# A change to a kernel

A Trainium2 kernel in raw Bass. Each change is traced through the code before it is run; then its result is given, and at the end why.

## The inputs

From the reference program:

~~~python
kernel_name = 'mk_xattn_seq_d2_seqx_r8_737aa5'
~~~

The reference program's inputs, by name, type and shape:

~~~text
x: float32 [16, 128, 256]
ctx_2048: float32 [16, 128, 256]
mask_Bx1xSxS2_ff0: float32 [16, 1, 128, 128]
L0_xattn_Wq: float32 [256, 256]
L0_xattn_bq: float32 [256]
L0_xattn_Wk: float32 [256, 64]
L0_xattn_bk: float32 [64]
L0_xattn_Wv: float32 [256, 64]
L0_xattn_bv: float32 [64]
L0_xattn_Wo: float32 [256, 256]
L0_xattn_bo: float32 [256]
L0_xattn_gamma: float32 [256]
L0_xattn_beta: float32 [256]
L1_xattn_Wq: float32 [256, 256]
L1_xattn_bq: float32 [256]
L1_xattn_Wk: float32 [256, 64]
L1_xattn_bk: float32 [64]
L1_xattn_Wv: float32 [256, 64]
L1_xattn_bv: float32 [64]
L1_xattn_Wo: float32 [256, 256]
L1_xattn_bo: float32 [256]
L1_xattn_gamma: float32 [256]
L1_xattn_beta: float32 [256]
~~~

## The kernel

This version passes the check below. Lines that stand in the diff are not repeated here, as marked.

~~~python
from contextlib import ExitStack
import concourse.bass as bass
import numpy as np
from concourse import mybir
F32 = mybir.dt.float32
BF16 = mybir.dt.bfloat16
I32 = mybir.dt.int32
ALU = mybir.AluOpType
ACT = mybir.ActivationFunctionType
AX = mybir.AxisListType
P = 128
LAYERS, BATCH, L, S, D = 2, 16, 128, 128, 256
HEADS, KV, HD = 32, 8, 8
GROUP = HEADS // KV
KT = D // P
UNITS = LAYERS * BATCH
PARTS = 3
TERM_ROWS = PARTS * PARTS * HD
STACK_ROWS = TERM_ROWS + PARTS
RING = 4
HALF = KV // 2
KVD = KV * HD
# ... lines 23 to 44 stand in the diff
        def sem(name):
            return ctx.enter_context(nc.semaphore(name))
        def sems(name, count):
            return [sem(f"{name}{n}") for n in range(count)]
# ... lines 49 to 63 stand in the diff
        awake = sb("awake", [P, 4 * P], BF16)
        qT = sb("qT", [P, 2, KT * L], F32)
        kT = sb("kT", [P, 2, S], F32)
        q_rest = sb("q_rest", [P, 2, KT * L], F32)
        k_rest = sb("k_rest", [P, 2, S], F32)
        q_parts = sb("q_parts", [P, 2, PARTS, KT * L], BF16)
        k_parts = sb("k_parts", [P, 2, PARTS, S], BF16)
# ... lines 71 to 82 stand in the diff
        z = sb("z", [P, D], F32)
        stats = sb("stats", [P, 6], F32)
        mean_var = sb("mean_var", [P, 2], F32)
        var_eps = sb("var_eps", [P, 1], F32)
        minus_half = sb("minus_half", [P, 1], F32)
        rstd = sb("rstd", [P, 1], F32)
# ... lines 89 to 118 stand in the diff
        max_rows_loaded = sems("max_rows_loaded", 2)
        y_left = sems("y_left", 2)
        awake_set = sem("awake_set")
        ident_step = sem("ident_step")
        consts_set = sem("consts_set")
# ... lines 124 to 152 stand in the diff
        ln_step = sem("ln_step")
        yT_ready = sem("yT_ready")
        yT_copied = sem("yT_copied")
        def split(engine, f, rest, parts, step, done):
            engine.tensor_tensor(rest, f, parts[0], ALU.subtract).then_inc(step, 1)
            engine.tensor_tensor(parts[1], f, parts[0], ALU.subtract).then_inc(step, 1)
            engine.wait_ge(step, done + 2)
            engine.tensor_tensor(parts[2], rest, parts[1], ALU.subtract).then_inc(step, 1)
        def split_qk(engine, u):
            two = u % 2
            need(engine, qk_read, reads_before(u) + 4)
            split(engine, qT[:, two], q_rest[:, two], [q_parts[:, two, n] for n in range(PARTS)],
                  q_split[two], PARTS * (u // 2))
            if u < BATCH:
# ... lines 167 to 186 stand in the diff
                sp.dma_start(q_scratch[u].rearrange("a p n -> p a n"), q_parts[:, two]).then_inc(q_stored[two], 16)
                if u < BATCH:
                    sp.wait_ge(k_split[two], PARTS * (u // 2 + 1))
                    for part in range(PARTS):
                        sp.dma_start(k_scratch[u, :, :, part].rearrange("a d (h s) -> (a d) h s", h=KV),
                                     k_parts[:, two, part]).then_inc(k_stored[two], 16)
            def load_stacks(u):
                layer, b = place(u)
                slot, two = u % RING, u % 2
                need(sp, scoresT_ready, KV * (u - RING + 1))
                if u < RING:
                    sp.wait_ge(k_padded, 1)
                sp.wait_ge(q_stored[two], 16 * (u // 2 + 1))
                sp.dma_start(q_stack[0:TERM_ROWS, slot].rearrange("p h l -> p (h l)"),
                             q_scratch[u].rearrange("a (d h) n -> (a d) (h n)", d=HD).unsqueeze(1)
                             .broadcast_to([PARTS * HD, PARTS, HEADS * L])).then_inc(stacks_loaded[slot], 16)
                if layer == 0:
                    sp.wait_ge(k_stored[two], 16 * PARTS * (u // 2 + 1))
                sp.dma_start(k_stack[0:TERM_ROWS, slot].rearrange("p h l -> p (h l)"),
                             k_scratch[b, layer].rearrange("d a n -> (d a) n").partition_broadcast(PARTS)
                             ).then_inc(stacks_loaded[slot], 16)
# ... lines 208 to 217 stand in the diff
            for t in range(-AHEAD, UNITS + 5):
                if live(t - 1):
                    load_max_rows(t - 1)
                if BATCH <= t - 4 < UNITS:
                    store_y(t - 4)
                if live(t + 2):
# ... lines 224 to 242 stand in the diff
                sp.wait_ge(k_stored[two], 16 * PARTS * BATCH // 2)
        @block.gpsimd
        def _(pool):
            nc.gpsimd.memset(awake[:], 0.0).then_inc(awake_set, 1)
            nc.gpsimd.memset(identf[:], 0.0).then_inc(ident_step, 1)
# ... lines 248 to 258 stand in the diff
                    pool.wait_ge(consts_set, 1)
                done = LN_STEPS * u
                pool.wait_ge(norm_step, NORM_STEPS * (u + 1))
                nc.gpsimd.tensor_tensor(rstd[:], var_eps[:], minus_half[:], ALU.pow).then_inc(ln_step, 1)
                pool.wait_ge(ln_step, done + 1)
                nc.gpsimd.tensor_scalar(normed[:], z[:], mean_var[:, 0:1], rstd[:, 0:1],
                                        ALU.subtract, ALU.mult).then_inc(ln_step, 1)
                pool.wait_ge(ln_step, done + 2)
                nc.gpsimd.tensor_tensor(scaled[:], normed[:], rows_sb[:, layer, D:2 * D], ALU.mult).then_inc(ln_step, 1)
                if layer == 1:
                    need(pool, y_left[u % 2], 16 * ((u - BATCH) // 2))
                pool.wait_ge(ln_step, done + 3)
                nc.gpsimd.tensor_tensor(x_sb[:, b] if layer == 0 else y[:, u % 2], scaled[:],
                                        rows_sb[:, layer, 2 * D:3 * D], ALU.add).then_inc(ln_step, 1)
            def add_bo(u):
                layer, b = place(u)
                if u == 0:
                    pool.wait_ge(rows_loaded, 16)
                if layer == 0 and b % X_GROUP == 0:
                    pool.wait_ge(x_loaded[b // X_GROUP], 16)
                if layer == 1:
                    pool.wait_ge(ln_step, LN_STEPS * (b + 1))
                need(pool, norm_step, NORM_STEPS * (u - 1) + 1)
                nc.gpsimd.tensor_tensor(x_bo[:], x_sb[:, b], rows_sb[:, layer, 0:D], ALU.add).then_inc(x_bo_ready, 1)
            for t in range(-AHEAD, UNITS + 5):
                if live(t - 4):
# ... lines 285 to 299 stand in the diff
                    return
                u, kv = g // KV, g % KV
# ... lines 302 to 370 stand in the diff
                if not live(u):
                    return
                dve.wait_ge(scores_ready, KV * u + kv + 1)
# ... lines 374 to 401 stand in the diff
                need(dve, ln_step, LN_STEPS * (u - 1) + 2)
                nc.vector.tensor_tensor(z[:], proj_ps, x_bo[:], ALU.add).then_inc(norm_step, 1)
                dve.wait_ge(norm_step, NORM_STEPS * u + 1)
                nc.vector.bn_stats(stats[:], z[:]).then_inc(norm_step, 1)
            def variance(u):
                dve.wait_ge(norm_step, NORM_STEPS * u + 2)
                nc.vector.bn_aggr(mean_var[:], stats[:]).then_inc(norm_step, 1)
# ... lines 409 to 465 stand in the diff
            def scoresT(g, masked):
                if not live(g // KV):
# ... lines 468 to 475 stand in the diff
                                      start=True, stop=not masked)
                if masked:
                    mm = nc.tensor.matmul(t_bank[kv % 2][:].rearrange("p (g l) -> p g l", g=GROUP),
# ... lines 479 to 555 stand in the diff
                for k in range(KT):
                    mm = nc.tensor.matmul(proj_ps, attnT[:, k], wo_sb[:, layer, k], start=(k == 0), stop=(k == KT - 1))
                mm.then_inc(proj_ready, 1)
# ... lines 559 to 611 stand in the diff
                for t in range(UNITS + 4):
                    phase(t, True)
            with pe.Else():
                for t in range(UNITS + 4):
                    phase(t, False)
def kernel(**inputs):
    import concourse.bacc as bacc
# ... lines 619 to 638 stand in the diff
    nc = bacc.Bacc("TRN2", target_bir_lowering=False, num_devices=1)
    arrays = {name: np.ascontiguousarray(a) for name, a in arrays.items()}
    args = [nc.dram_tensor(name, a.shape, mybir.dt.from_np(a.dtype), kind="ExternalInput").ap()
            for name, a in arrays.items()]
    result = nc.dram_tensor("result", (BATCH, L, D), F32, kind="ExternalOutput").ap()
    cross_attention(nc, *args, result)
    done = run_bass_kernel_spmd(nc, [arrays], core_ids=[0])
    return done.results[0]["result"]
~~~

## The check

Each version is built for the chip and then run in the instruction-level simulator with its race detector on. The run must end, and the outputs must be finite and agree with the reference within bounds. A version can fail by a data race, a semaphore race, a deadlock, NaN or inf, wrong values, a read of memory that it has not written, or a refusal by the build. The simulator fills memory that was never written with NaN and refuses most reads of bytes that still belong to an earlier tile. The race detector takes semaphore waits and drains, with what follows from them, as order. Queue order serves between TensorE's matmuls and transposes, except in the row-tile case below; on another engine it does not order a compute instruction's write after an earlier compute instruction's read, whatever the distance. It also counts as data races, when nothing orders them, two engines on one PSUM bank and 32-partition quadrant, reads included; two matmuls from different row tiles of one tiling mode into one bank and quadrant; and two Pool instructions in which different Q7 cores both read or both write the same 16 partitions, the cores being counted from each operand's start partition. A wait on an engine's compute instruction covers its earlier compute instructions. Most reads of SBUF or PSUM bytes last written under another tensor's name are refused, padding included.

## Change 1, to the kernel above

~~~diff
--- before.py
+++ after.py
@@ -23,22 +23,28 @@
 SCALE = float(HD) ** -0.5
 EPS = 1e-6
 TWO_ONES = float(np.array([0x3F803F80], np.uint32).view(np.float32)[0])
-LAG = 14
+LAG = 15
 AHEAD = 3
 V_AHEAD = 1
 X_GROUP = 4
-MAXT_STEPS, NORM_STEPS, LN_STEPS = 4, 4, 4
-STACK_DMAS, INPUT_DMAS = 2, 2
+S_BANKS = 3
+INPUT_GROUPS = ((0, 1), (1, 2), (2, 4), (4, 8), (8, 12), (12, 16))
+MAXT_STEPS, FLIP_STEPS, NORM_STEPS, LN_STEPS = 3, 4, 4, 4
+STACK_DMAS = 2
+LEAD = KT * D
+VW = 4 * HD
 def live(u):
     return 0 <= u < UNITS
 def place(u):
     return u // BATCH, u % BATCH
 def reads_before(u):
     return 6 * min(u, BATCH) + 4 * max(u - BATCH, 0)
+def input_group(b):
+    return next(n for n, (first, end) in enumerate(INPUT_GROUPS) if first <= b < end)
 def need(engine, sem, count):
     if count > 0:
         engine.wait_ge(sem, count)
-def cross_attention(nc, x, xT, ctxT, mask, w_q, w_kv, w_o, b_q, b_k, rows, out):
+def cross_attention(nc, x, inputs, mask, lead, w_q1, w_kv, w_o, rows, out):
     with ExitStack() as ctx:
         def sb(name, shape, dt):
             return ctx.enter_context(nc.sbuf_tensor(name, shape, dt))
@@ -49,15 +55,13 @@
         q_scratch = nc.dram_tensor("q_scratch", (UNITS, PARTS, P, KT * L), BF16).ap()
         k_scratch = nc.dram_tensor("k_scratch", (BATCH, LAYERS, HD, PARTS, KV * S), BF16).ap()
         x_sb = sb("x_sb", [P, BATCH, D], F32)
-        xT_sb = sb("xT_sb", [P, KT, BATCH, L], F32)
-        ctx_sb = sb("ctx_sb", [P, RING, KT, S], F32)
+        in_sb = sb("in_sb", [P, BATCH, 2, KT, L], F32)
         mask_sb = sb("mask_sb", [P, BATCH, S], F32)
-        wq_sb = sb("wq_sb", [P, LAYERS, KT, D], F32)
+        lead_sb = sb("lead_sb", [P, LEAD + LAYERS * KT + 1], F32)
+        wq1_sb = sb("wq1_sb", [P, LEAD], F32)
         wkv_sb = sb("wkv_sb", [P, KT, 2, LAYERS * KVD], F32)
         wo_sb = sb("wo_sb", [P, LAYERS, KT, D], F32)
-        bq_sb = sb("bq_sb", [P, LAYERS, KT], F32)
-        bq_scaled = sb("bq_scaled", [P, LAYERS, KT], F32)
-        bk_sb = sb("bk_sb", [LAYERS * KVD, 1], F32)
+        bq_scaled = sb("bq_scaled", [P, LAYERS * KT], F32)
         bv_sb = sb("bv_sb", [P, LAYERS, KVD], F32)
         rows_sb = sb("rows_sb", [P, LAYERS, 3 * D], F32)
         identf = sb("identf", [P, P], F32)
@@ -71,12 +75,12 @@
         q_stack = sb("q_stack", [P, RING, HEADS, L], BF16)
         k_stack = sb("k_stack", [P, RING, KV, S], BF16)
         row_max = sb("row_max", [P, 2, HEADS], F32)
-        max_parts = sb("max_parts", [HEADS, 2, PARTS, L], BF16)
-        v_ones = sb("v_ones", [P, RING, KV, 32], F32)
-        v_later = sb("v_later", [P, BATCH, KV, 32], F32)
+        max_parts = sb("max_parts", [PARTS * HEADS, 2, L], BF16)
+        v_ones = sb("v_ones", [P, RING, KV * VW + 2 * HD], F32)
+        v_later = sb("v_later", [P, BATCH, KV * VW + 2 * HD], F32)
         probs = sb("probs", [P, 2, KV, GROUP * L], F32)
-        oT_sb = sb("oT_sb", [P, 2, GROUP * L], F32)
-        recip = sb("recip", [P, 2, 16], F32)
+        o_sb = sb("o_sb", [P, 16 * VW], F32)
+        recip = sb("recip", [P, HEADS], F32)
         attn = sb("attn", [P, D], F32)
         attnT = sb("attnT", [P, KT, L], F32)
         x_bo = sb("x_bo", [P, D], F32)
@@ -89,30 +93,30 @@
         normed = sb("normed", [P, D], F32)
         scaled = sb("scaled", [P, D], F32)
         y = sb("y", [P, 2, D], F32)
-        mask_top = sb("mask_top", [P, 1], F32)
-        mask_any = sb("mask_any", [P, 1], F32)
-        mask_flag = sb("mask_flag", [P, 1], I32)
+        mask_sum = sb("mask_sum", [P, HEADS], F32)
+        mask_any = sb("mask_any", [1, 1], F32)
+        mask_flag = sb("mask_flag", [1, 1], I32)
         def bank(name):
             return ctx.enter_context(nc.psum_tensor(name, [P, 512], F32))
-        s_bank = [bank("s_bank0"), bank("s_bank1")]
+        s_bank = [bank(f"s_bank{n}") for n in range(S_BANKS)]
         t_bank = [bank("t_bank0"), bank("t_bank1")]
         oT_bank = bank("oT_bank")
-        o_bank = bank("o_bank")
-        qk_bank = bank("qk_bank")
+        qkv_bank = bank("qkv_bank")
         misc_bank = bank("misc_bank")
         maxT_ps = misc_bank[0:HEADS, 0:L]
         rest_ps = misc_bank[0:HEADS, L:2 * L]
-        v_ps = misc_bank[:, 2 * L:3 * L]
         proj_ps = misc_bank[:, 0:D]
-        wq_loaded = sems("wq_loaded", LAYERS)
+        def project_bank(u):
+            return t_bank[u - 1] if u in (1, 2) else qkv_bank
+        lead_loaded = sem("lead_loaded")
+        wq1_loaded = sem("wq1_loaded")
         wkv_loaded = sem("wkv_loaded")
-        biases_loaded = sem("biases_loaded")
         bv_loaded = sem("bv_loaded")
         rows_loaded = sem("rows_loaded")
         wo_loaded = sem("wo_loaded")
         masks_loaded = sem("masks_loaded")
         x_loaded = sems("x_loaded", BATCH // X_GROUP)
-        inputs_loaded = sems("inputs_loaded", RING)
+        inputs_loaded = sems("inputs_loaded", len(INPUT_GROUPS))
         stacks_loaded = sems("stacks_loaded", RING)
         q_stored = sems("q_stored", 2)
         k_stored = sems("k_stored", 2)
@@ -124,29 +128,26 @@
         k_padded = sem("k_padded")
         v_padded = sem("v_padded")
         v_later_padded = sem("v_later_padded")
+        sum_cleared = sem("sum_cleared")
         bias_scaled = sem("bias_scaled")
-        top_found = sem("top_found")
+        sum_found = sem("sum_found")
+        sumT_ready = sem("sumT_ready")
         any_found = sem("any_found")
         flag_ready = sem("flag_ready")
-        qk_projected = sem("qk_projected")
+        qkv_projected = sem("qkv_projected")
         qk_read = sem("qk_read")
         q_split = sems("q_split", 2)
         k_split = sems("k_split", 2)
-        v_projected = sem("v_projected")
         v_ready = sem("v_ready")
         scores_ready = sem("scores_ready")
         max_done = sem("max_done")
         maxT_ready = sem("maxT_ready")
+        max_high = sem("max_high")
         maxT_step = sem("maxT_step")
         scoresT_ready = sem("scoresT_ready")
         exp_done = sem("exp_done")
         oT_ready = sem("oT_ready")
-        oT_copied = sem("oT_copied")
-        o_ready = sem("o_ready")
-        recip_done = sem("recip_done")
-        o_normed = sem("o_normed")
-        attnT_ready = sem("attnT_ready")
-        attnT_copied = sem("attnT_copied")
+        flip_step = sem("flip_step")
         proj_ready = sem("proj_ready")
         x_bo_ready = sem("x_bo_ready")
         norm_step = sem("norm_step")
@@ -167,20 +168,20 @@
                 need(engine, qk_read, reads_before(u + 1))
                 split(engine, kT[:, two], k_rest[:, two], [k_parts[:, two, n] for n in range(PARTS)],
                       k_split[two], PARTS * (u // 2))
+        def blocks_of(v):
+            return v[:, :, 0:KV * VW].rearrange("p r (h c) -> p r h c", c=VW)
         block = ctx.enter_context(nc.Block())
-        xT_d = xT.rearrange("(k p) b l -> p k b l", p=P)
         rows_d = rows.rearrange("(a n) -> a n", a=LAYERS)
-        def load_inputs(engine, b):
-            for to, from_ in ((xT_sb[:, :, b], xT_d[:, :, b]),
-                              (ctx_sb[:, b % RING], ctxT[b].rearrange("(k p) s -> p k s", p=P))):
-                engine.dma_start(to, from_).then_inc(inputs_loaded[b % RING], 16)
+        def load_inputs(engine, group):
+            first, end = INPUT_GROUPS[group]
+            engine.dma_start(in_sb[:, first:end].rearrange("p b a k l -> p (b a k l)"),
+                             inputs[:, first:end].rearrange("p b a k l -> p (b a k l)")).then_inc(inputs_loaded[group], 16)
         @block.sync
         def _(sp):
-            sp.dma_start(wq_sb[:, 0], w_q[0].rearrange("(k p) n -> p k n", p=P)).then_inc(wq_loaded[0], 16)
-            sp.dma_start(wkv_sb[:].rearrange("p k a n -> p k (a n)"),
-                         w_kv.rearrange("(k p) n -> p k n", p=P)).then_inc(wkv_loaded, 16)
-            load_inputs(sp, 1)
-            sp.dma_start(mask_sb[:], mask.rearrange("b o l s -> l (b o) s")).then_inc(masks_loaded, 16)
+            sp.dma_start(lead_sb[:], lead).then_inc(lead_loaded, 16)
+            sp.dma_start(wkv_sb[:].rearrange("p k a n -> p (k a n)"), w_kv).then_inc(wkv_loaded, 16)
+            sp.dma_start(mask_sb[:].rearrange("p b s -> p (b s)"), mask).then_inc(masks_loaded, 16)
+            load_inputs(sp, 2)
             def store_parts(u):
                 two = u % 2
                 sp.wait_ge(q_split[two], PARTS * (u // 2 + 1))
@@ -208,10 +209,8 @@
             def load_max_rows(u):
                 slot, two = u % RING, u % 2
                 need(sp, scoresT_ready, KV * (u - RING + 1))
-                for part, step in enumerate((1, 3, 4)):
-                    sp.wait_ge(maxT_step, MAXT_STEPS * u + step)
-                    sp.dma_start(q_stack[TERM_ROWS + part:TERM_ROWS + part + 1, slot],
-                                 max_parts[:, two, part]).then_inc(max_rows_loaded[two], 16)
+                sp.wait_ge(maxT_step, MAXT_STEPS * (u + 1))
+                sp.dma_start(q_stack[TERM_ROWS:STACK_ROWS, slot], max_parts[:, two]).then_inc(max_rows_loaded[two], 16)
             def store_y(u):
                 sp.wait_ge(ln_step, LN_STEPS * (u + 1))
                 sp.dma_start(out[u - BATCH], y[:, u % 2]).then_inc(y_left[u % 2], 16)
@@ -224,19 +223,17 @@
                     load_stacks(t + 2)
                 if live(t + AHEAD):
                     store_parts(t + AHEAD)
-                b = t + 5
-                if 2 <= b < BATCH:
-                    need(sp, v_projected, b - RING + 1)
-                    load_inputs(sp, b)
-                if t == -1:
+                if t in (-2, 2, 6):
+                    load_inputs(sp, 3 + (t + 2) // 4)
+                if t == 0:
                     sp.dma_start(rows_sb[:], rows_d[:, 0:3 * D].partition_broadcast(P)).then_inc(rows_loaded, 16)
-                if t >= 0 and t % X_GROUP == 0 and t < BATCH:
-                    sp.dma_start(x_sb[:, t:t + X_GROUP],
-                                 x[t:t + X_GROUP].rearrange("b l d -> l b d")).then_inc(x_loaded[t // X_GROUP], 16)
+                if t > 0 and t % X_GROUP == 1 and t < BATCH:
+                    sp.dma_start(x_sb[:, t - 1:t - 1 + X_GROUP],
+                                 x[t - 1:t - 1 + X_GROUP].rearrange("b l d -> l b d")).then_inc(x_loaded[t // X_GROUP], 16)
                 if t == 1:
-                    sp.dma_start(wo_sb[:], w_o.rearrange("a (k p) n -> p a k n", p=P)).then_inc(wo_loaded, 16)
-                if t == 2:
-                    sp.dma_start(wq_sb[:, 1], w_q[1].rearrange("(k p) n -> p k n", p=P)).then_inc(wq_loaded[1], 16)
+                    sp.dma_start(wo_sb[:].rearrange("p a k n -> p (a k n)"), w_o).then_inc(wo_loaded, 16)
+                if t == 3:
+                    sp.dma_start(wq1_sb[:], w_q1).then_inc(wq1_loaded, 16)
             for two in range(2):
                 sp.wait_ge(y_left[two], 16 * BATCH // 2)
                 sp.wait_ge(q_stored[two], 16 * UNITS // 2)
@@ -248,11 +245,11 @@
             pool.wait_ge(ident_step, 1)
             nc.gpsimd.affine_select(out=identf[:], in_=identf[:], compare_op=ALU.not_equal, fill=1.0, base=0,
                                     pattern=[[-1, P]], channel_multiplier=1).then_inc(ident_step, 1)
+            nc.gpsimd.memset(mask_sum[:], 0.0).then_inc(sum_cleared, 1)
             nc.gpsimd.memset(minus_half[:], -0.5).then_inc(consts_set, 1)
-            nc.gpsimd.memset(v_later[:], 1.0).then_inc(v_later_padded, 1)
-            def flags():
-                pool.wait_ge(top_found, 1)
-                nc.gpsimd.partition_all_reduce(mask_any[:], mask_top[:], P, bass.bass_isa.ReduceOp.max).then_inc(any_found, 1)
+            nc.gpsimd.memset(v_later[:], 0.0).then_inc(v_later_padded, 1)
+            pool.wait_ge(v_later_padded, 1)
+            nc.gpsimd.memset(blocks_of(v_later)[:, :, :, 3 * HD:4 * HD], 1.0).then_inc(v_later_padded, 1)
             def layer_norm(u):
                 layer, b = place(u)
                 if u == 0:
@@ -285,15 +282,12 @@
                     layer_norm(t - 4)
                 if live(t - 3):
                     add_bo(t - 3)
-                if 0 < t + AHEAD < UNITS:
+                if 2 <= t + AHEAD < UNITS:
                     split_qk(pool, t + AHEAD)
-                if t == -2:
-                    flags()
         @block.scalar
         def _(act):
             load_inputs(act, 0)
-            act.dma_start(bq_sb[:], b_q).then_inc(biases_loaded, 16)
-            act.dma_start(bk_sb[:], b_k).then_inc(biases_loaded, 16)
+            load_inputs(act, 1)
             act.dma_start(bv_sb[:], rows_d[:, 3 * D:3 * D + KVD].partition_broadcast(P)).then_inc(bv_loaded, 16)
             def exp(g):
                 if not live(g // KV):
@@ -302,69 +296,73 @@
                 act.wait_ge(scoresT_ready, g + 1)
                 need(act, oT_ready, 2 * (u - 2) + kv // HALF + 1)
                 nc.scalar.activation(probs[:, u % 2, kv], t_bank[kv % 2][:], ACT.Exp).then_inc(exp_done, 1)
-            def copy_oT(u, half):
-                act.wait_ge(oT_ready, 2 * u + half + 1)
-                need(act, o_ready, 2 * (u - 1) + half + 1)
-                nc.scalar.activation(oT_sb[:, half], oT_bank[:], ACT.Copy).then_inc(oT_copied, 1)
             def read_q(u, k):
                 layer, two = u // BATCH, u % 2
                 if k == 0:
-                    act.wait_ge(qk_projected, u + 1)
+                    act.wait_ge(qkv_projected, u + 1)
                     need(act, q_split[two], PARTS * (u // 2))
                     need(act, q_stored[two], 16 * (u // 2))
                 for q in (qT[:, two, k * L:(k + 1) * L], q_parts[:, two, 0, k * L:(k + 1) * L]):
-                    nc.scalar.activation(q, qk_bank[:, k * L:(k + 1) * L], ACT.Identity,
-                                         bias=bq_scaled[:, layer, k:k + 1], scale=SCALE).then_inc(qk_read, 1)
+                    nc.scalar.activation(q, project_bank(u)[:, k * L:(k + 1) * L], ACT.Identity,
+                                         bias=bq_scaled[:, layer * KT + k:layer * KT + k + 1],
+                                         scale=SCALE).then_inc(qk_read, 1)
             def read_k(u):
                 two = u % 2
                 need(act, k_split[two], PARTS * (u // 2))
                 need(act, k_stored[two], 16 * PARTS * (u // 2))
                 for k in (kT[:, two], k_parts[:, two, 0]):
-                    nc.scalar.activation(k, qk_bank[:, D:D + S], ACT.Identity, bias=bk_sb[:, 0:1]).then_inc(qk_read, 1)
-            def copy_attnT(u):
-                act.wait_ge(attnT_ready, u + 1)
-                need(act, proj_ready, u)
-                nc.scalar.activation(attnT[:], o_bank[:, 0:D].rearrange("p (k l) -> p k l", k=KT),
-                                     ACT.Copy).then_inc(attnT_copied, 1)
+                    nc.scalar.activation(k, project_bank(u)[:, D:D + S], ACT.Identity,
+                                         bias=lead_sb[:, LEAD + LAYERS * KT:]).then_inc(qk_read, 1)
+            def max_first(u):
+                act.wait_ge(maxT_ready, u + 1)
+                need(act, max_rows_loaded[u % 2], 16 * (u // 2))
+                nc.scalar.activation(max_parts[0:HEADS, u % 2], maxT_ps, ACT.Copy).then_inc(max_high, 1)
             def copy_yT(b):
                 act.wait_ge(yT_ready, b + 1)
-                nc.scalar.activation(xT_sb[:, :, b], qk_bank[:, 0:KT * L].rearrange("p (k l) -> p k l", k=KT),
+                nc.scalar.activation(in_sb[:, b, 0].rearrange("p k l -> p (k l)"), qkv_bank[:, 0:KT * L],
                                      ACT.Copy).then_inc(yT_copied, 1)
-            act.wait_ge(biases_loaded, 32)
-            nc.scalar.activation(bq_scaled[:], bq_sb[:], ACT.Copy, scale=SCALE).then_inc(bias_scaled, 1)
+            def sum_mask():
+                act.wait_ge(masks_loaded, 16)
+                act.wait_ge(sum_cleared, 1)
+                nc.scalar.activation(probs[:, 0, 0:KV // 2].rearrange("p h n -> p (h n)"),
+                                     mask_sb[:].rearrange("p b s -> p (b s)"), ACT.Abs,
+                                     accum_out=mask_sum[:, 0:1]).then_inc(sum_found, 1)
+            act.wait_ge(lead_loaded, 16)
+            nc.scalar.activation(bq_scaled[:], lead_sb[:, LEAD:LEAD + LAYERS * KT], ACT.Copy,
+                                 scale=SCALE).then_inc(bias_scaled, 1)
             act.wait_ge(bias_scaled, 1)
             for t in range(-AHEAD, UNITS + 5):
                 g = KV * t - LAG
                 exp(g)
-                if live(t - 3):
-                    copy_oT(t - 3, 1)
                 exp(g + 1)
+                if live(t - 1):
+                    max_first(t - 1)
+                exp(g + 2)
                 if live(t + AHEAD):
                     read_q(t + AHEAD, 0)
-                exp(g + 2)
+                exp(g + 3)
                 if live(t + AHEAD):
                     read_q(t + AHEAD, 1)
+                exp(g + 4)
                 if t + AHEAD < BATCH:
                     read_k(t + AHEAD)
-                exp(g + 3)
-                exp(g + 4)
-                if live(t - 3):
-                    copy_attnT(t - 3)
+                if t == -AHEAD:
+                    sum_mask()
+                    act.wait_ge(sum_found, 1)
                 exp(g + 5)
-                if live(t - 2):
-                    copy_oT(t - 2, 0)
+                exp(g + 6)
+                exp(g + 7)
                 if 0 <= t - 4 < BATCH:
                     copy_yT(t - 4)
-                exp(g + 6)
-                exp(g + 7)
         @block.vector
         def _(dve):
             nc.vector.memset(k_stack[64:96].rearrange("p r h l -> p (r h l)").bitcast(F32), TWO_ONES).then_inc(k_padded, 1)
-            nc.vector.memset(v_ones[:], 1.0).then_inc(v_padded, 1)
-            def flags():
-                dve.wait_ge(masks_loaded, 16)
-                nc.vector.tensor_reduce(mask_top[:], mask_sb[:], AX.XY, ALU.max,
-                                        apply_absolute_value=True).then_inc(top_found, 1)
+            nc.vector.memset(v_ones[:], 0.0).then_inc(v_padded, 1)
+            dve.wait_ge(v_padded, 1)
+            nc.vector.memset(blocks_of(v_ones)[:, :, :, 3 * HD:4 * HD], 1.0).then_inc(v_padded, 1)
+            def flag():
+                dve.wait_ge(sumT_ready, 1)
+                nc.vector.tensor_reduce(mask_any[:], misc_bank[0:1, 0:P], AX.X, ALU.max).then_inc(any_found, 1)
                 dve.wait_ge(any_found, 1)
                 nc.vector.tensor_scalar(mask_flag[:], mask_any[:], 0.0, None, ALU.not_equal).then_inc(flag_ready, 1)
             def maximum(u, kv):
@@ -374,28 +372,35 @@
                 if kv == 0:
                     need(dve, maxT_ready, u - 1)
                 nc.vector.tensor_reduce(row_max[:, u % 2, GROUP * kv:GROUP * (kv + 1)],
-                                        s_bank[kv % 2][:].rearrange("p (g s) -> p g s", g=GROUP),
+                                        s_bank[(KV * u + kv) % S_BANKS][:].rearrange("p (g s) -> p g s", g=GROUP),
                                         AX.X, ALU.max, negate=True).then_inc(max_done, 1)
             def max_rows(u):
-                parts, done = max_parts[:, u % 2], MAXT_STEPS * u
-                dve.wait_ge(maxT_ready, u + 1)
-                need(dve, max_rows_loaded[u % 2], 16 * PARTS * (u // 2))
-                nc.vector.tensor_copy(parts[:, 0], maxT_ps).then_inc(maxT_step, 1)
-                dve.wait_ge(maxT_step, done + 1)
-                nc.vector.tensor_tensor(rest_ps, maxT_ps, parts[:, 0], ALU.subtract).then_inc(maxT_step, 1)
-                dve.wait_ge(maxT_step, done + 2)
-                nc.vector.tensor_copy(parts[:, 1], rest_ps).then_inc(maxT_step, 1)
-                dve.wait_ge(maxT_step, done + 3)
-                nc.vector.tensor_tensor(parts[:, 2], rest_ps, parts[:, 1], ALU.subtract).then_inc(maxT_step, 1)
-            def normalise(u, half):
-                o = o_bank[:].rearrange("p (n c) -> p n c", c=32)
-                dve.wait_ge(o_ready, 2 * u + half + 1)
-                nc.vector.reciprocal(recip[:, half], o[:, :, HD]).then_inc(recip_done, 1)
-                dve.wait_ge(recip_done, 2 * u + half + 1)
-                need(dve, attnT_ready, u)
-                nc.vector.tensor_tensor(attn[:, half * P:(half + 1) * P].rearrange("p (n c) -> p n c", c=HD),
-                                        o[:, :, 0:HD], recip[:, half].unsqueeze(2).broadcast_to([P, 16, HD]),
-                                        ALU.mult).then_inc(o_normed, 1)
+                high, mid, low = (max_parts[HEADS * n:HEADS * (n + 1), u % 2] for n in range(PARTS))
+                dve.wait_ge(max_high, u + 1)
+                nc.vector.tensor_tensor(mid, maxT_ps, high, ALU.subtract).then_inc(maxT_step, 1)
+                nc.vector.tensor_tensor(rest_ps, maxT_ps, high, ALU.subtract).then_inc(maxT_step, 1)
+                dve.wait_ge(maxT_step, MAXT_STEPS * u + 2)
+                nc.vector.tensor_tensor(low, rest_ps, mid, ALU.subtract).then_inc(maxT_step, 1)
+            def blocks(v):
+                return v.rearrange("p (b n c) -> p b n c", b=4, n=4)
+            def flip_o(u):
+                dve.wait_ge(oT_ready, 2 * (u + 1))
+                nc.vector.transpose(blocks(o_sb[:]), oT_bank[:].rearrange("p (n b l) -> p b n l", n=4, b=4)
+                                    ).then_inc(flip_step, 1)
+            def reciprocal(u):
+                dve.wait_ge(flip_step, FLIP_STEPS * u + 1)
+                o = o_sb[:].rearrange("p (n c) -> p n c", c=2 * HD)
+                nc.vector.reciprocal(recip[:], o[:, :, HD]).then_inc(flip_step, 1)
+            def normalise(u):
+                dve.wait_ge(flip_step, FLIP_STEPS * u + 2)
+                o = o_sb[:].rearrange("p (n c) -> p n c", c=2 * HD)
+                nc.vector.tensor_tensor(attn[:].rearrange("p (n d) -> p n d", d=HD), o[:, :, 0:HD],
+                                        recip[:].unsqueeze(2).broadcast_to([P, HEADS, HD]), ALU.mult).then_inc(flip_step, 1)
+            def flip_attn(u):
+                dve.wait_ge(flip_step, FLIP_STEPS * u + 3)
+                need(dve, proj_ready, u)
+                nc.vector.transpose(attnT[:].rearrange("p k (b l) -> p b k l", b=4),
+                                    attn[:].rearrange("p (b k c) -> p b k c", b=4, k=KT)).then_inc(flip_step, 1)
             def residual(u):
                 dve.wait_ge(proj_ready, u + 1)
                 dve.wait_ge(x_bo_ready, u + 1)
@@ -409,57 +414,66 @@
                 dve.wait_ge(norm_step, NORM_STEPS * u + 3)
                 nc.vector.tensor_scalar(var_eps[:], mean_var[:, 1:2], EPS, None, ALU.add).then_inc(norm_step, 1)
             def values(b):
+                v_ps = project_bank(b + 2)[:, D + S:D + 2 * S]
                 def heads(v):
                     return v.rearrange("p (h d) -> p h d", d=HD)
                 if b == 0:
                     dve.wait_ge(bv_loaded, 16)
-                    dve.wait_ge(v_padded, 1)
-                    dve.wait_ge(v_later_padded, 1)
-                dve.wait_ge(v_projected, b + 1)
+                    dve.wait_ge(v_padded, 2)
+                    dve.wait_ge(v_later_padded, 2)
+                dve.wait_ge(qk_read, reads_before(b + 3))
                 need(dve, oT_ready, 2 * (b - RING + 1))
-                for layer, to in ((0, v_ones[:, b % RING, :, 0:HD]), (1, v_later[:, b, :, 0:HD])):
-                    nc.vector.tensor_tensor(to, heads(v_ps[:, layer * KVD:(layer + 1) * KVD]), heads(bv_sb[:, layer]),
+                for layer, to in ((0, v_ones[:, b % RING]), (1, v_later[:, b])):
+                    nc.vector.tensor_tensor(to[:, 2 * HD:].rearrange("p (h c) -> p h c", c=VW)[:, :, 0:HD],
+                                            heads(v_ps[:, layer * KVD:(layer + 1) * KVD]), heads(bv_sb[:, layer]),
                                             ALU.add).then_inc(v_ready, 1)
             for t in range(-AHEAD, UNITS + 5):
                 if t == -AHEAD:
                     split_qk(dve, 0)
-                    flags()
+                    flag()
+                if t == -AHEAD + 1:
+                    split_qk(dve, 1)
                 maximum(t, 0)
+                if live(t - 4):
+                    variance(t - 4)
+                maximum(t, 1)
+                if live(t - 3):
+                    flip_o(t - 3)
+                maximum(t, 2)
+                if live(t - 3):
+                    reciprocal(t - 3)
                 if live(t - 1):
                     max_rows(t - 1)
-                maximum(t, 1)
-                maximum(t, 2)
-                if live(t - 3):
-                    normalise(t - 3, 1)
                 maximum(t, 3)
+                if live(t - 3):
+                    normalise(t - 3)
                 maximum(t, 4)
+                if live(t - 3):
+                    flip_attn(t - 3)
+                maximum(t, 5)
                 if 0 <= t + V_AHEAD < BATCH:
                     values(t + V_AHEAD)
-                maximum(t, 5)
                 maximum(t, 6)
+                maximum(t, 7)
                 if live(t - 3):
                     residual(t - 3)
-                maximum(t, 7)
-                if live(t - 2):
-                    normalise(t - 2, 0)
-                if live(t - 3):
-                    variance(t - 3)
         @block.tensor
         def _(pe):
             def scores(u, kv, masked):
                 if not live(u):
                     return
                 layer, b = place(u)
-                slot = u % RING
+                slot, n = u % RING, KV * u + kv
+                to = s_bank[n % S_BANKS]
                 if kv == 0:
                     pe.wait_ge(stacks_loaded[slot], 16 * STACK_DMAS * (u // RING + 1))
-                need(pe, max_done, KV * u + kv - 1)
+                need(pe, max_done, n - S_BANKS + 1)
                 for g in range(GROUP):
-                    mm = nc.tensor.matmul(s_bank[kv % 2][:, g * S:(g + 1) * S],
+                    mm = nc.tensor.matmul(to[:, g * S:(g + 1) * S],
                                           q_stack[0:TERM_ROWS, slot, GROUP * kv + g], k_stack[0:TERM_ROWS, slot, kv],
                                           start=(g == 0), stop=(g == GROUP - 1 and not masked), skip_group_check=True)
                 if masked:
-                    mm = nc.tensor.matmul(s_bank[kv % 2][:].rearrange("p (g s) -> p g s", g=GROUP), identf[:],
+                    mm = nc.tensor.matmul(to[:].rearrange("p (g s) -> p g s", g=GROUP), identf[:],
                                           mask_sb[:, b:b + 1].broadcast_to([P, GROUP, S]),
                                           start=False, stop=True, skip_group_check=True)
                 mm.then_inc(scores_ready, 1)
@@ -468,8 +482,11 @@
                     return
                 u, kv = g // KV, g % KV
                 slot, two = u % RING, u % 2
+                if g == 0:
+                    pe.wait_ge(qk_read, reads_before(AHEAD))
+                    pe.wait_ge(v_ready, 2)
                 if kv == 0:
-                    pe.wait_ge(max_rows_loaded[two], 16 * PARTS * (u // 2 + 1))
+                    pe.wait_ge(max_rows_loaded[two], 16 * (u // 2 + 1))
                 need(pe, exp_done, g - 1)
                 mm = nc.tensor.matmul(t_bank[kv % 2][:], k_stack[0:STACK_ROWS, slot, kv],
                                       q_stack[0:STACK_ROWS, slot, GROUP * kv:GROUP * (kv + 1)],
@@ -479,77 +496,64 @@
                                           mask_sb[:, u % BATCH], identf[:].unsqueeze(1).broadcast_to([P, GROUP, L]),
                                           start=False, stop=True)
                 mm.then_inc(scoresT_ready, 1)
-            def project_qk(u):
+            def project(u):
                 layer, b = place(u)
+                to = project_bank(u)
                 if u == 0:
-                    pe.wait_ge(wq_loaded[0], 16)
+                    pe.wait_ge(lead_loaded, 16)
                 if u == BATCH:
-                    pe.wait_ge(wq_loaded[1], 16)
-                need(pe, qk_read, reads_before(u))
+                    pe.wait_ge(wq1_loaded, 16)
+                if u >= AHEAD:
+                    pe.wait_ge(qk_read, reads_before(u))
+                    need(pe, v_ready, 2 * min(u - 2, BATCH))
                 need(pe, yT_copied, min(u - AHEAD - 4, BATCH))
-                if layer == 0:
-                    pe.wait_ge(inputs_loaded[b % RING], 16 * INPUT_DMAS * (b // RING + 1))
+                if layer == 0 and b == INPUT_GROUPS[input_group(b)][0]:
+                    pe.wait_ge(inputs_loaded[input_group(b)], 16)
+                w = (lead_sb if layer == 0 else wq1_sb)[:, 0:LEAD].rearrange("p (k n) -> p k n", k=KT)
                 for n in range(KT):
                     for k in range(KT):
-                        mm = nc.tensor.matmul(qk_bank[:, n * L:(n + 1) * L], wq_sb[:, layer, k, n * P:(n + 1) * P],
-                                              xT_sb[:, k, b],
+                        mm = nc.tensor.matmul(to[:, n * L:(n + 1) * L], w[:, k, n * P:(n + 1) * P], in_sb[:, b, 0, k],
                                               start=(n == 0 and k == 0), stop=(k == KT - 1), skip_group_check=True)
+                if u == 0:
+                    pe.wait_ge(wkv_loaded, 16)
                 if layer == 0:
-                    if u == 0:
-                        pe.wait_ge(wkv_loaded, 16)
                     for k in range(KT):
-                        mm = nc.tensor.matmul(qk_bank[:, D:D + S], wkv_sb[:, k, 0], ctx_sb[:, b % RING, k],
+                        mm = nc.tensor.matmul(to[:, D:D + S], wkv_sb[:, k, 0], in_sb[:, b, 1, k],
                                               start=False, stop=(k == KT - 1), skip_group_check=True)
-                mm.then_inc(qk_projected, 1)
-            def project_v(b, t):
-                if live(t - 1):
-                    pe.wait_ge(maxT_step, MAXT_STEPS * t)
-                else:
-                    need(pe, v_ready, 2 * b)
-                for k in range(KT):
-                    mm = nc.tensor.matmul(v_ps, ctx_sb[:, b % RING, k], wkv_sb[:, k, 1],
-                                          start=(k == 0), stop=(k == KT - 1))
-                mm.then_inc(v_projected, 1)
+                if 0 <= u - 2 < BATCH:
+                    for k in range(KT):
+                        mm = nc.tensor.matmul(to[:, D + S:D + 2 * S], in_sb[:, u - 2, 1, k], wkv_sb[:, k, 1],
+                                              start=False, stop=(k == KT - 1), skip_group_check=True)
+                mm.then_inc(qkv_projected, 1)
             def transpose_max(u):
                 pe.wait_ge(max_done, KV * (u + 1))
                 if live(u - 3):
                     pe.wait_ge(norm_step, NORM_STEPS * (u - 3) + 1)
                 else:
-                    pe.wait_ge(v_ready, 2 * (u + 2))
+                    need(pe, maxT_step, MAXT_STEPS * u)
                 nc.tensor.transpose(maxT_ps, row_max[:, u % 2], identf[:]).then_inc(maxT_ready, 1)
             def probs_v(u, half):
                 layer, b = place(u)
                 pe.wait_ge(exp_done, KV * u + HALF * (half + 1))
-                need(pe, oT_copied, 2 * u + half)
                 if half == 0:
+                    need(pe, flip_step, FLIP_STEPS * (u - 1) + 1)
                     pe.wait_ge(v_ready, 2 * min(u + 1, BATCH))
-                for j in range(HALF):
-                    kv = half * HALF + j
-                    v = v_ones[:, b % RING, kv] if layer == 0 else v_later[:, b, kv]
-                    mm = nc.tensor.matmul(oT_bank[32 * j:32 * (j + 1)], v, probs[:, u % 2, kv], start=True, stop=True)
+                for odd in range(2):
+                    for j in range(HALF):
+                        kv = half * HALF + j
+                        first = kv * VW + 2 * HD * (1 - odd)
+                        v = v_ones[:, b % RING, first:first + VW] if layer == 0 else v_later[:, b, first:first + VW]
+                        mm = nc.tensor.matmul(
+                            oT_bank[32 * j:32 * (j + 1), half * 2 * L:(half + 1) * 2 * L].rearrange("p (a l) -> p a l", a=2), v,
+                            probs[:, u % 2, kv].rearrange("p (a c l) -> p c a l", a=2, c=2)[:, odd],
+                            start=(odd == 0), stop=(odd == 1), skip_group_check=True)
                 mm.then_inc(oT_ready, 1)
-            def transpose_o(u, half):
-                pe.wait_ge(oT_copied, 2 * u + half + 1)
-                if half == 1:
-                    pe.wait_ge(o_normed, 2 * u + 1)
-                else:
-                    need(pe, attnT_copied, u)
-                for g in range(GROUP):
-                    mm = nc.tensor.transpose(o_bank[:, g * P:(g + 1) * P], oT_sb[:, half, g * L:(g + 1) * L], identf[:])
-                mm.then_inc(o_ready, 1)
-            def transpose_attn(u):
-                pe.wait_ge(o_normed, 2 * (u + 1))
-                for k in range(KT):
-                    mm = nc.tensor.transpose(o_bank[:, k * L:(k + 1) * L], attn[:, k * P:(k + 1) * P], identf[:])
-                mm.then_inc(attnT_ready, 1)
             def project_out(u, t):
                 layer = u // BATCH
-                pe.wait_ge(attnT_copied, u + 1)
+                pe.wait_ge(flip_step, FLIP_STEPS * (u + 1))
                 if u == 0:
                     pe.wait_ge(wo_loaded, 16)
-                if t + V_AHEAD < BATCH:
-                    pe.wait_ge(v_ready, 2 * (t + V_AHEAD + 1))
-                elif live(t - 1):
+                if live(t - 1):
                     pe.wait_ge(maxT_step, MAXT_STEPS * t)
                 else:
                     need(pe, norm_step, NORM_STEPS * (u - 1) + 1)
@@ -559,53 +563,49 @@
             def transpose_y(b, t):
                 pe.wait_ge(ln_step, LN_STEPS * (b + 1))
                 need(pe, qk_read, reads_before(min(t + AHEAD + 1, UNITS)))
+                need(pe, v_ready, 2 * min(t + AHEAD - 1, BATCH))
                 for k in range(KT):
-                    mm = nc.tensor.transpose(qk_bank[:, k * L:(k + 1) * L], x_sb[:, b, k * P:(k + 1) * P], identf[:])
+                    mm = nc.tensor.transpose(qkv_bank[:, k * L:(k + 1) * L], x_sb[:, b, k * P:(k + 1) * P], identf[:])
                 mm.then_inc(yT_ready, 1)
             def phase(t, masked):
                 g = KV * t - LAG
                 scores(t, 0, masked)
                 scoresT(g, masked)
+                if live(t - 3):
+                    probs_v(t - 3, 1)
+                scores(t, 1, masked)
+                scoresT(g + 1, masked)
                 if live(t - 1):
                     transpose_max(t - 1)
-                if live(t + AHEAD):
-                    project_qk(t + AHEAD)
-                scores(t, 1, masked)
-                scoresT(g + 1, masked)
-                if live(t - 3):
-                    transpose_o(t - 3, 1)
                 scores(t, 2, masked)
                 scoresT(g + 2, masked)
+                if live(t + AHEAD):
+                    project(t + AHEAD)
                 scores(t, 3, masked)
                 scoresT(g + 3, masked)
-                if 0 <= t + V_AHEAD < BATCH:
-                    project_v(t + V_AHEAD, t)
-                if live(t - 3):
-                    transpose_attn(t - 3)
                 scores(t, 4, masked)
                 scoresT(g + 4, masked)
                 if live(t - 2):
                     probs_v(t - 2, 0)
+                scores(t, 5, masked)
+                scoresT(g + 5, masked)
+                scores(t, 6, masked)
+                scoresT(g + 6, masked)
+                if live(t - 3):
+                    project_out(t - 3, t)
+                scores(t, 7, masked)
+                scoresT(g + 7, masked)
                 if 0 <= t - 4 < BATCH:
                     transpose_y(t - 4, t)
-                scores(t, 5, masked)
-                scoresT(g + 5, masked)
-                if live(t - 3):
-                    project_out(t - 3, t)
-                scores(t, 6, masked)
-                scoresT(g + 6, masked)
-                if live(t - 2):
-                    transpose_o(t - 2, 0)
-                scores(t, 7, masked)
-                scoresT(g + 7, masked)
-                if live(t - 2):
-                    probs_v(t - 2, 1)
             pe.wait_ge(awake_set, 1)
-            for n in range(8):
+            for n in range(9):
                 nc.tensor.matmul(s_bank[n % 2][:], awake[:, 0:P], awake[:], start=True, stop=True)
+            project(0)
+            project(1)
             pe.wait_ge(ident_step, 2)
-            for t in range(-AHEAD, 0):
-                phase(t, False)
+            pe.wait_ge(sum_found, 1)
+            nc.tensor.transpose(misc_bank[0:HEADS, 0:P], mask_sum[:], identf[:]).then_inc(sumT_ready, 1)
+            project(2)
             pe.wait_ge(flag_ready, 1)
             any_mask = pe.value_load(mask_flag[0:1, 0:1])
             with pe.If(any_mask):
@@ -619,20 +619,23 @@
     from concourse.bass_utils import run_bass_kernel_spmd
     def both(name):
         return [np.asarray(inputs[f"L{n}_xattn_{name}"]) for n in range(LAYERS)]
+    def by_partition(w):
+        return w.reshape(KT, P, -1).transpose(1, 0, 2).reshape(P, -1)
     q_order = np.arange(D).reshape(HEADS // 2, 2, HD).transpose(1, 2, 0).reshape(-1)
     k_order = np.arange(KVD).reshape(KV, HD).T.reshape(-1)
-    o_order = np.arange(D).reshape(2, HALF, GROUP, HD).transpose(0, 2, 1, 3).reshape(-1)
     x, context = np.asarray(inputs["x"]), np.asarray(inputs["ctx_2048"])
+    w_q = [by_partition(w[:, q_order]) for w in both("Wq")]
+    b_q = [b[q_order].reshape(KT, P).T for b in both("bq")]
+    b_k = np.concatenate([b[k_order] for b in both("bk")])[:, None]
+    transposed = np.stack([x, context]).transpose(3, 1, 0, 2).reshape(KT, P, BATCH, 2, L)
     arrays = {
         "x": x,
-        "xT": x.transpose(2, 0, 1),
-        "ctxT": context.transpose(0, 2, 1),
-        "mask": np.asarray(inputs["mask_Bx1xSxS2_ff0"]),
-        "w_q": np.stack([w[:, q_order] for w in both("Wq")]),
-        "w_kv": np.concatenate([w[:, k_order] for w in both("Wk")] + both("Wv"), axis=1),
-        "w_o": np.stack([w[o_order] for w in both("Wo")]),
-        "b_q": np.stack([b[q_order].reshape(KT, P) for b in both("bq")]).transpose(2, 0, 1),
-        "b_k": np.concatenate([b[k_order] for b in both("bk")])[:, None],
+        "inputs": transposed.transpose(1, 2, 3, 0, 4),
+        "mask": np.asarray(inputs["mask_Bx1xSxS2_ff0"])[:, 0].transpose(1, 0, 2).reshape(L, BATCH * S),
+        "lead": np.concatenate([w_q[0], *b_q, b_k], axis=1),
+        "w_q1": w_q[1],
+        "w_kv": by_partition(np.concatenate([w[:, k_order] for w in both("Wk")] + both("Wv"), axis=1)),
+        "w_o": np.concatenate([by_partition(w) for w in both("Wo")], axis=1),
         "rows": np.stack([np.concatenate(r) for r in zip(both("bo"), both("gamma"), both("beta"), both("bv"))]),
     }
     arrays["rows"] = arrays["rows"].reshape(-1)
~~~

### Trace

1. The diff in order.
- Constants: LAG 15, three score banks, MAXT_STEPS 3, FLIP_STEPS 4, six input groups.
- Buffers: `in_sb` replaces `xT_sb`/`ctx_sb`; `lead_sb` holds wq layer 0 and biases; `max_parts` becomes [96,2,128]; V blocks gain 16 columns; `o_sb` replaces `oT_sb`.
- PSUM: `s_bank` x3, `t_bank` x2, `oT_bank`, `qkv_bank`, `misc_bank`. `project_bank` lends `t_bank` to units 1 and 2.
- SP: packed loads, one max-row DMA per unit.
- Pool: `mask_sum` memset, V padding, split from unit 2.
- ACT: `max_first`, `sum_mask`, no copies of oT or attnT.
- DVE: flag from PSUM, shorter `max_rows`, two transposes, later `variance`, `values` after the ACT reads.
- PE: V merged in `project`, paired `probs_v`, new phase order and prologue.
- Host: packed arrays, no `o_order`.

2. Space. PSUM has 3+2+1+1+1 = 8 banks of 2 KiB, exactly full. SBUF: `in_sb` is 32 KiB where 20 KiB stood, `v_later` 17 KiB; the visible buffers come to roughly 190 KiB against about 208 usable. Both fit.

3. Host layouts. `inputs` becomes (P, B, 2, KT, L), matching `in_sb`. `lead` is 512+2+2+1 = 517 columns, as `LEAD + LAYERS * KT + 1`; bias index `layer * KT + k` and the last column for bk agree. `w_kv` and `w_o` match "(k a n)" and "(a k n)". Argument order equals dict order.

4. Is input arrival covered? `project(b)` waits only at a group's first b, but runs in b order. Groups 0, 1 come from ACT, 2 from SP, 3 to 5 at t=-2, 2, 6; b=4, 8, 12 are projected at t=1, 5, 9. Each group has its own semaphore. Closed.

5. Prologue. `project(0)` and `project(1)` go to `qkv_bank` and `t_bank0`. ACT reads unit 0, then `sum_mask` writes probs[:,0,0:4], 2048 elements, equal to 16*128, and waits `sum_found`, so later Exp writes are ordered. PE waits `sum_found`, transposes mask_sum [128,32] into misc_bank[0:32,0:128]; `sum_cleared` is covered through ACT. DVE `flag` reads row 0 and PE waits `flag_ready` before using misc again. DVE splits 0, then the flag, then 1; SP needs split 0 first. No cycle.

6. `project` accumulation. The first matmul alone has start; by the Trainium skill's PSUM page it clears the whole bank's bits, so Q, K and V columns overwrite first and add after. V of b=u-2 sits at columns 384:512. For u=3: qk_read 18 and v_ready 2. A middle unit u=t+3 needs v_ready 2(t+1), given by `values(t)` in DVE phase t-1. Last V: u=17, b=15, `reads_before(18)` = 96+8 = 104, reached by ACT at t=14.

7. Do ACT and DVE meet on qkv_bank? `values(b)` waits `reads_before(b + 3)`, all reads of that projection. `transpose_y` waits those and v_ready 2*min(t+2,16). The next project waits yT_copied t-3. `t_bank` reuse: `scoresT` at g==0 waits 18 reads and v_ready 2, covering units 1 and 2. Closed.

8. Score banks. scores n waits max_done n-2, so maxima through n-3 are finished, the bank's last user. For t_bank, exp_done g-1 covers g-2.

9. Max rows. ACT writes high at partitions 0:32 after maxT_ready and the earlier DMA's 16*(u//2). DVE writes mid at 32:64 and rest in PSUM, waits +2, then low at 64:96. Each instruction has one PSUM and one SBUF tensor input, so the two-SBUF-input quadrant hazard and the two-PSUM-input rule are not met. Is rest_ps's rewrite ordered after low(u-1)? `max_high` leads through maxT_ready to residual(u-3), later on DVE than low(u-1); for small u `transpose_max` waits maxT_step 3u. The DMA's 96x128 source has the element order of rows 72:75 by 32 by 128.

10. misc_bank. `transpose_max(t-1)` waits residual(t-4); `project_out(t-3)` waits maxT_step 3t; at t=33, u=30 it waits residual(29). Closed.

11. `probs_v`. A block is 16 zeros, V8, ones8. odd=0 slices [V,1,0,0]; odd=1 slices [0,0,V,1]; the last odd=0 slice for kv=7 starts at 240 and ends at 272, the width. start on odd=0 clears each quadrant's bits, then odd=1 adds. Half 1 clears half 0's bits after its group ended, and data stays. Exp counts: half 1 of t-3 needs 8t-16, half 0 of t-2 needs 8t-12, both scores issued earlier.

12. Indices through the flips. `o_sb[32j+l, b, n, c] = oT[32j+c, n*128+b*32+l]`, n=2*half+a. Entries of 16 give values 0:8 and the sum at 8. attn column is b*64+half*32+a*16+odd*8+d; the second flip gives attnT[32j+g*8+d, half, b*32+l] with g=2a+odd. Feature half*128+j*32+g*8+d is plain head order, so dropping `o_order` is right. The 32x32 blocks suit the VectorE transpose in the Trainium skill; whether the builder takes these four-dimensional patterns is not shown.

13. DVE hazards. flip_o(u) rewrites o_sb without a direct wait on normalise(u-1), but `flip_attn(u-1)` already waited FLIP_STEPS*(u-1)+3 on DVE. attn's rewrite waits 4u+2, past flip_attn(u-1). attnT waits proj_ready u. `probs_v` half 0 waits flip_step 4(u-1)+1.

14. Cycles in phase t. flip_o needs `probs_v(t-3,1)` issued after scores(t,0); max_rows needs ACT after exp(g+1), whose scoresT precedes; project_out needs flip_attn after maximum 4; PE scores 5 and 6 need maxima 2 and 3. SP load_stacks(t+2) needs scoresT through g+6, after load_max_rows. residual needs pool steps fed by variance(t-4) earlier. No loop appears.

15. Forecast: a pass. The riskiest new access is the o_sb rewrite by `flip_o`, closed by `dve.wait_ge(flip_step, FLIP_STEPS * u + 3)` of the previous unit. The remaining doubt is build acceptance of the transposes and the reshaping DMA.

Verdict before the run: it passes the check (chance of passing: 82 in 100).

### Result

The version passed the check. It also gave the right result on a Trainium2 chip.

## Why change 1 passed

A near version failed with a data race:

~~~text
PsumBankConflict: PSUM bank conflict (core 0): DVE READ(t_bank1) and the earlier Activation READ(t_bank1) both use PSUM bank 4, partitions 0-31, and nothing orders them: the earlier instruction is Activation instruction #21 and engine DVE is only synchronized with Activation instructions through #17.
Prior Instruction I-1088 : ACT Activation out=[dt.bfloat16@q_parts_set+128:[[1536, 128], [1, 128]]] in=[dt.float32@t_bank1_set+128:[[512, 128], [1, 128]], dt.float32@bq_scaled_set+1:[[4, 128], [1, 1]], 0.3535533905932738, 0] func=ActivationFunctionType.Identity  update:S[qk_read]++1
[cut]
~~~

From that version to this one:

~~~diff
--- before.py
+++ after.py
@@ -422,5 +422,5 @@
                     dve.wait_ge(v_padded, 2)
                     dve.wait_ge(v_later_padded, 2)
-                dve.wait_ge(qkv_projected, b + 3)
+                dve.wait_ge(qk_read, reads_before(b + 3))
                 need(dve, oT_ready, 2 * (b - RING + 1))
                 for layer, to in ((0, v_ones[:, b % RING]), (1, v_later[:, b])):
@@ -451,7 +451,7 @@
                 if live(t - 3):
                     flip_attn(t - 3)
+                maximum(t, 5)
                 if 0 <= t + V_AHEAD < BATCH:
                     values(t + V_AHEAD)
-                maximum(t, 5)
                 maximum(t, 6)
                 maximum(t, 7)
~~~

The delicate place is V merged into `project`. Q, K and V of one projection share a PSUM bank, ACT reads Q and K, and DVE reads V from columns 384:512. If both engines waited only on `qkv_projected`, nothing would order their reads.

The line that keeps it right is `dve.wait_ge(qk_read, reads_before(b + 3))`. For b=0 it asks for 18, the six ACT reads of each of units 0, 1 and 2, so DVE enters the bank after ACT has left. In the other direction, `project`, `transpose_y` and the first `scoresT` wait on both `qk_read` and `v_ready`.

The near version had `dve.wait_ge(qkv_projected, b + 3)`, the event that also releases ACT. Its message names a DVE read and an Activation Identity read on `t_bank1`. `project_bank` gives that bank to unit 2 alone, and the +128 output with `bq_scaled_set+1` is the k=1 write of `q_parts`. The DVE side is `values(0)`, the only DVE code that reads that bank. The diff also moves `maximum(t, 5)`, but at t=-1, where `values(0)` runs, no maximum is live, so the wait alone makes the fault.

The rule comes from the check and the message, and the Trainium skill's PSUM page agrees: two engines on one bank and quadrant collide, reads included, even at disjoint columns. The near version on a chip: not run.

The trace in hindsight. The forecast was right. Step 7 decided it: "`values(b)` waits `reads_before(b + 3)`, all reads of that projection" is the line whose loss failed the near version. Step 15 put the greatest risk on the `o_sb` rewrite, which the quoted wait does close. Step 14 left out the wait in `values(t+1)`: ACT's `read_k(t+3)` follows `exp(g+4)`, whose scoresT(g+4) is issued on PE behind scores(t,4), and that needs only the maxima through maximum(t,1), so no cycle arises. The pass settles the doubt in steps 12 and 15 about the builder's acceptance of the four-dimensional transposes and the reshaping DMA, and the right result on the chip supports the index work of step 12.

To carry over. When a merged projection puts the results of two reading engines in one PSUM bank, check that the second reader waits on the first reader's completion; waiting on the matmul alone leaves two reads of one bank and quadrant unordered, even at different columns.
